# A change to a kernel

A Trainium2 kernel in raw Bass. Each change is traced through the code before it is run; then its result is given, and at the end why.

## The inputs

From the reference program:

~~~python
kernel_name = 'mk_hybrid_d1_jaxref_r8_1c411d'
~~~

The reference program's inputs, by name, type and shape:

~~~text
L0_attn_a_x: float32 [16, 256, 128]
L0_attn_a_W_q: float32 [128, 128]
L0_attn_a_W_k: float32 [128, 128]
L0_attn_a_W_v: float32 [128, 128]
L0_attn_b_qkv_w: float32 [384, 128]
L0_attn_b_qkv_b: float32 [384]
L0_attn_b_out_w: float32 [128, 128]
L0_attn_b_out_b: float32 [128]
L0_ffn_gate_w: float32 [128, 8]
L0_ffn_gate_b: float32 [8]
L0_ffn_sh_w1: float32 [128, 512]
L0_ffn_sh_b1: float32 [512]
L0_ffn_sh_w2: float32 [512, 128]
L0_ffn_sh_b2: float32 [128]
L0_ffn_ew1: float32 [8, 128, 512]
L0_ffn_eb1: float32 [8, 512]
L0_ffn_ew2: float32 [8, 512, 128]
L0_ffn_eb2: float32 [8, 128]
~~~

## The kernel

This version passes the check below. Parts that the changes do not touch are left out, as marked.

~~~python
from contextlib import ExitStack
import concourse.bass as bass
from concourse import mybir
F32 = mybir.dt.float32
F16 = mybir.dt.float16
I32 = mybir.dt.int32
ALU = mybir.AluOpType
ACT = mybir.ActivationFunctionType
AX_X = mybir.AxisListType.X
ds = bass.ds
def build(nc, x, W_q, W_k, W_v, qkv_w, qkv_b, out_w, out_b, gate_w, gate_b, sh_w1, sh_b1, sh_w2,
          sh_b2, ew1, eb1, ew2, eb2, out):
    NBATCH, SEQ, D = x.shape
    P = 128
    T = NBATCH * SEQ // P
    CB = SEQ // P
    E, _, I = ew1.shape
    NE = E + 1
    CH = I // P
    TOPK = 2
    BT = 2
    BR = BT * P
    NBLK = (TOPK * T * P + E * (BR - 1)) // BR
    LOOPED = (NBLK - 3) // 4
    REST = NBLK - 4 * LOOPED
# ... lines 26 to 28 left out
    RW = 2 * D + 2 * E
    ER = T * P + BR
# ... lines 31 to 34 left out
    NG = 4
    GT, GB = T // NG, NBATCH // NG
# ... lines 37 to 42 left out
    XS = 8.0
# ... lines 44 to 58 left out
    with ctx:
        def sb(name, shape, dt):
            return ctx.enter_context(nc.sbuf_tensor(name, shape, dt))
        def sem(name):
            return ctx.enter_context(nc.semaphore(name))
        xres = sb("xres", [P, T, D], F32)
        xn = sb("xn", [P, T, D], F32)
        hl = sb("hl", [P, T, RW], F16)
        xT = sb("xT", [P, T, 2 * P], F16)
# ... lines 68 to 79 left out
        ident16 = sb("ident16", [P, P], F16)
# ... lines 81 to 121 left out
        xg = sb("xg", [P, 4, 2 * BR], F16)
# ... lines 123 to 132 left out
        brow_i = sb("brow_i", [P, NBLK], I32)
# ... lines 134 to 147 left out
        bexp = sb("bexp", [P, NBLK, E], F32)
        bexpf = sb("bexpf", [P, NBLK], F32)
        bexp_i = sb("bexp_i", [P, NBLK], I32)
# ... lines 151 to 153 left out
        ps = ctx.enter_context(nc.psum_tensor("ps", [P, 8, 512], F32))
        rows_dram = nc.dram_tensor("rows0", [T * P, 2 * D], F16, kind="Internal").ap()
        y_dram = nc.dram_tensor("ysorted0", [NT * P, D], F32, kind="Internal").ap()
        region_dram = nc.dram_tensor("rows1", [E * ER + BR, RW], F16, kind="Internal").ap()
        ytok_dram = nc.dram_tensor("ytok1", [TOPK * T * P, D], F32, kind="Internal").ap()
        qk_dram = nc.dram_tensor("qk1", [2, HG, P, 2 * SEQ], F16, kind="Internal")
        erow = gy[:, :, :, :].rearrange("p v u d -> p (v u d)").bitcast(F16)[:, 0:4 * BT * RW].rearrange(
            "p (v t n) -> p v t n", v=4, t=BT)
        shifted = onerow[:, :, :, :, :].rearrange("p u c k n -> p (u c k n)").bitcast(F32)[:, 0:T * E].rearrange(
# ... lines 163 to 168 stand in the diff
            "p (v t n) -> p v t n", v=4, t=BT)[:, :, :, D:D + E]
        pad_dest = pad[:, :].bitcast(I32)[:, D:D + E]
        glog = cum[:, :, :].rearrange("p e t -> p (e t)")[:, 0:3 * GT * E].rearrange("p (t e) -> p t e", e=E)
# ... lines 172 to 190 left out
        ahi, alo = xg[:, 0, 0:SEQ], xg[:, 1, 0:SEQ]
        def part(at, n, dt=F32):
            return scratch[:, at:at + n].bitcast(dt) if dt != F32 else scratch[:, at:at + n]
# ... lines 194 to 197 left out
        grow = part(0, 8 * D, F16).rearrange("p (u n) -> p u n", u=8)
# ... lines 199 to 211 left out
        for at, n, b in ((B2, D, sh_b2), (BV, D, qkv_b[2 * D:3 * D]), (BO, D, out_b), (BQK, D, qkv_b[0:D]),
                         (BQK + D, D, qkv_b[D:2 * D]), (BG, E, gate_b)):
            rows = min(P, n)
# ... lines 215 to 217 left out
        x_in = [sem(f"x_in{g}") for g in range(NG)]
# ... lines 219 to 237 left out
        class Ln:
# ... lines 239 to 242 left out
            rstd = sem("ln_rstd")
            norm = sem("ln_norm")
            hi = sem("ln_hi")
# ... lines 246 to 252 stand in the diff
            stats = sem("n_stats")
            merge = sem("n_merge")
            var = sem("n_var")
# ... lines 256 to 259 left out
            lo = sem("n_lo")
            turned = sem("n_turned")
            xT = sem("n_xT")
        class Post:
# ... lines 264 to 269 left out
            lo = sem("p_lo")
            added = sem("p_added")
            turned = sem("p_turned")
            xT = sem("p_xT")
# ... lines 274 to 283 left out
            table = sem("p_table")
            padded = sem("p_padded")
            load = [sem(f"p_load{v}") for v in range(4)]
# ... lines 287 to 300 left out
        class Moe:
            def __init__(self, r):
                self.ahead = AHEAD[r]
                if r == 0:
# ... lines 305 to 307 left out
                    self.step = sem("m0_step")
# ... lines 309 to 313 left out
                    self.index = sem("m0_index")
                    self.tok = sem("m0_tok")
                    self.rows_out = sem("m0_rows_out")
                    self.rows = [sem(f"m0_rows{u}") for u in range(4)]
                    self.ygath = [sem(f"m0_ygath{u}") for u in range(4)]
                self.up = sem(f"m{r}_up")
                self.gelu = sem(f"m{r}_gelu")
                self.hi = sem(f"m{r}_hi")
# ... lines 322 to 338 stand in the diff
            return ps[:, 2 * (b % 2):2 * (b % 2) + 2, :]
        def gate_bank(b):
# ... lines 341 to 344 left out
        ROOTS = ps[:, 7, 0:2 * CB * 2].rearrange("p (t j) -> p t j", j=2)
        WB = ps[:, 0, :]
# ... lines 347 to 352 stand in the diff
            full = sem("t_full")
            hi = sem("t_hi")
# ... lines 355 to 371 left out
        AT = {"maxima1": 1, "back0": 1, "turn": 2, "QK": 4, "values": 5, "back1": 6, "maxima0": 9, "attn": 9, "out": 12}
# ... lines 373 to 408 left out
        LAST = NBATCH - 1
        def attention(start, body, end):
# ... lines 411 to 421 left out
            at, before = len(first) + len(second), second
            for b in range(NBATCH):
                output, ahead, project = b > 0, b < LAST, b < LAST - 1
                kinds = names(b, output, ahead, project, project)
                group = b // GB + 3 if b % GB == 1 and b < LAST - 2 else None
                split = sum(t <= CB * (b + 2) for t, _ in NEXT)
                body(b, b % 2, Body(b, at, kinds, last_fills(b - 1, before), group, split), output, ahead, project)
                at, before = at + len(kinds), kinds
# ... lines 430 to 433 left out
        TB = [ps[:, u, :].bitcast(F16) for u in range(2)]
        LB = [ps[:, 4 + u, :].bitcast(F16) for u in range(4)]
# ... lines 436 to 442 left out
        def group(ap, g):
            return ap[:, ds(GT * g, GT), :]
# ... lines 445 to 448 left out
        def laid_rows(par, r, last, at=0):
# ... lines 450 to 454 left out
        def block_rows(row):
            return region_dram[ds(row, BR), :].rearrange("(j p) n -> p j n", p=P)
# ... lines 457 to 460 left out
        def two(ap, t):
            return ap[:, ds(2 * t, 2), :]
        @block.sync
        def _(sp):
            sp.dma_start(batches(xrows, 0), batches(xd, 0)).then_inc(x_in[0], 16)
            for i, w in enumerate((W_q, W_k, W_v)):
                sp.dma_start(wnat[:, i, :], w).then_inc(wa_in, 16)
            for g in range(1, NG):
                sp.dma_start(batches(xrows, g), batches(xd, g)).then_inc(x_in[g], 16)
# ... lines 470 to 474 left out
            for at, n, rows, c, b in BIASES:
                sp.dma_start(bnat[0:rows, c:c + n // rows], b).then_inc(bias_in, 16)
# ... lines 477 to 480 left out
            def one(w, e):
                return w[ds(e, 1), :, :].rearrange("a p n -> (a p) n")
# ... lines 483 to 490 left out
            for at, n, rows, c, b in BIASES:
                for r, half in ((0, bhi), (1, blo)):
                    sp.dma_start(bt[r:r + 1, at:at + n], half[0:rows, c:c + n // rows]).then_inc(bias_rows, 16)
# ... lines 494 to 497 left out
            sp.dma_start(block_rows(E * ER), pads()).then_inc(Post.padded, 16)
            for par in range(2):
                sp.dma_start(laid_rows(par, 3, [[1, 2 * SEQ]]), fixed[:, :]).then_inc(fixed_in, 16)
            def store_rows():
                m, l = moe[0], Ln
# ... lines 503 to 518 stand in the diff
                    skip_runtime_bounds_check_because="VectorE kept it within 0 and that")[1]
            def load_blocks():
                sp.wait_ge(Post.table, 1)
                ends = registers(pad_i, 0, E, E * ER - BR)
                for x in range(E):
                    sp.dma_start(block_rows(ends[x]), pads()).then_inc(Post.padded, 16)
                sp.wait_ge(Post.padded, 16 * (E + 1))
# ... lines 526 to 545 stand in the diff
                    sp.dma_start(laid_rows(b % 2, r, [[3 * SEQ, 2], [1, SEQ]]), qkhi[:, b % 2, :]).then_inc(Att.laid, 16)
            def lay_low(b):
                sp.wait_ge(Att.qk, b + 1)
                sp.dma_start(laid_rows(b % 2, 2, [[1, SEQ]]), qklo[:, b % 2, 0:SEQ]).then_inc(Att.laid, 16)
                sp.dma_start(laid_rows(b % 2, 0, [[1, SEQ]], at=SEQ), qklo[:, b % 2, SEQ:2 * SEQ]).then_inc(Att.laid, 16)
# ... lines 551 to 579 left out
            def load_results():
                m = moe[1]
                for u in range(4):
                    sp.wait_ge(m.y_out[u], 16 * BT * len(range(u, NBLK, 4)))
# ... lines 584 to 592 left out
            for first, n in STORES:
                sp.wait_ge(moe[1].last, added(CB * (first + n) // GC))
                sp.dma_start(od[:, ds(first, n), :], xrows[:, ds(first, n), :]).then_inc(stored, 16)
            sp.wait_ge(stored, 16 * len(STORES))
        @block.gpsimd
        def _(pool):
# ... lines 599 to 657 left out
            with pool.Fori(0, E // 2 - 1) as i:
                split_expert(2 * i, 1, 32 * (i + 1))
                split_expert(2 * i + 1, 0, 32 * (i + 2))
            pool.wait_ge(Ln.lo, NG)
            for g in range(NG):
                pool.tensor_tensor(group(xres, g), group(xres, g), group(xn, g), ALU.add).then_inc(Ln.added, 1)
# ... lines 664 to 669 left out
            def moe_rows():
                m = moe[0]
                for u in range(4):
                    pool.sem_inc(m.y_out[u], 16)
# ... lines 674 to 680 stand in the diff
                            pool.wait_ge(m.down, m.ahead + f - 6)
                        pool.indirect_dma_start(grow[:, BT * (f % 4) + t, :], None, rows_dram,
                                                bass.IndirectOffsetOnAxis(ap=tok_i[:, n:n + 1], axis=0))\
                            .then_inc(m.rows[f % 4], 16)
                pool.wait_ge(m.rows_out, 16 * NG)
                for f in range(NBLK):
                    fetch_rows(f)
                for u in range(4):
                    pool.wait_ge(m.y_out[u], 16 * (len(range(u, NBLK, 4)) + 1))
            m0 = moe[0]
            shared = m0.ahead + NBLK
            result = 2 + NBLK + m0.ahead
            RAMP = ((), ((m0.y, result + 1),), ((m0.gelu, shared + 3),), ((m0.y, result + 2),),
                    ((m0.gelu, shared + 4),), ((m0.y, result + 3),), (), ((m0.gelu, shared + 5),),
                    ((Next.lo, 1),), ((Next.turned, 1),), ((Next.xT, 1),), ((Att.full, 1),),
                    ((Att.hi, 1),), ((Att.qk, 1),), ((Next.norm, 2),), ((Next.lo, 2),),
                    ((Next.turned, 2),), ((Next.xT, 2),), ((Att.hi, 2),), ((Att.qk, 2),))
            GATHER_AT = {6: 7, 7: 16, 8: 44, 9: 50, 10: 57, 11: 64, 12: 121, 13: 126, 14: 133, 15: 140}
            BEHIND_ATTENTION = ((Att.prob, 253), (Att.prob, 254), (Att.prob, 255), (Att.prob, 256), (Att.pv, 64), (Att.oT, 32),
                                (Att.attn, 32), (Att.ahi, 16), (Att.alo, 16), (Att.done, 16), (Post.var, NG),
                                (Post.norm, NG), (Post.hi, NG), (Post.lo, NG), (Post.turned, 2), (Post.turned, 4))
# ... lines 702 to 708 left out
            def fetch_y(f):
                for c in range(CB):
                    for k in range(TOPK):
# ... lines 712 to 717 left out
                        pool.indirect_dma_start(gy[:, f % 4, TOPK * c + k, :], None, y_dram,
                                                bass.IndirectOffsetOnAxis(ap=slot_i[:, k, t:t + 1], axis=0))\
                            .then_inc(moe[0].ygath[f % 4], 16)
            def combine(f):
                pool.wait_ge(moe[0].ygath[f % 4], 64 * (f // 4 + 1))
# ... lines 723 to 726 left out
                pool.tensor_tensor(two(xres, f), two(xres, f), y[:, :, 0, :], ALU.add).then_inc(Next.combined, 1)
# ... lines 728 to 734 left out
            def next_rows(g):
                first, n = NEXT[g]
                pool.wait_ge(Next.lo, g)
# ... lines 738 to 746 left out
                pool.tensor_tensor(h[:, :, D:2 * D], xnb, h[:, :, 0:D], ALU.subtract).then_inc(Next.lo, 1)
# ... lines 748 to 754 left out
            def post_lo(g):
                pool.wait_ge(Post.hi, g + 1)
                h = group(hl, g)
                pool.tensor_tensor(h[:, :, D:2 * D], group(xn, g), h[:, :, 0:D], ALU.subtract).then_inc(Post.lo, 1)
# ... lines 759 to 784 left out
            def post_send(first, end):
                g = first // GT
                assert (end - 1) // GT == g
                pool.wait_ge(Post.lo, g + 1)
                pool.wait_ge(Post.slot, max(g, 1))
                for t in range(first, end):
                    for k in range(TOPK):
# ... lines 792 to 795 left out
                        pool.indirect_dma_start(
                            region_dram, bass.IndirectOffsetOnAxis(ap=slot_i[:, k, t:t + 1], axis=0),
                            hl[:, t, :], None).then_inc(moe[0].rows[n % 4], 16)
            def send_results():
                m = moe[1]
                most = pool.to_reg(TOPK * T * P - 1)
                for n in range(NBLK):
                    u = n % 4
                    pool.wait_ge(m.y, 2 + m.ahead + n + 1)
                    for t in range(BT):
                        if t and n + 3 < NBLK:
                            pool.wait_ge(m.up, m.ahead + n + 4)
# ... lines 808 to 815 left out
            pool.wait_ge(moe[0].ygath[1], 64)
# ... lines 817 to 819 left out
            pool.wait_ge(moe[0].last, 2)
            fetch_y(4)
            next_root(2)
            pool.wait_ge(moe[0].y, 2 + NBLK + NS)
            for g in range(3, len(NEXT)):
                first = NEXT[g][0] // CB
                for f in range(first, first + GB):
# ... lines 827 to 829 left out
                    if f + 1 < first + GB:
                        if f < 7:
                            pool.wait_ge(moe[0].last, 2 * (f - 2))
# ... lines 833 to 849 left out
            for g in range(1, NG):
                post_send(GT * g, GT * (g + 1))
            send_results()
        @block.tensor
        def _(pe):
# ... lines 855 to 870 stand in the diff
                        o = GATE[:, E * t:E * (t + 1)]
                        hi, lo = xT[:, t, 0:P], xT[:, t, P:2 * P]
                        mm(o, hi, gws[:, 0, :], True, False)
                        mm(o, hi, gws[:, 1, :], False, False)
# ... lines 875 to 886 stand in the diff
                def turn(b):
                    if b % GB == 0:
                        pe.wait_ge(x_in[b // GB], 16)
                    if b >= 1:
                        pe.wait_ge(Ln.xT, b)
                    for c in range(CB):
                        last = pe.transpose(TURNED_X[:, c * P:(c + 1) * P], xres[:, CB * b + c, :], ident32[:, :])
                    last.then_inc(Ln.turned, 1)
# ... lines 895 to 899 left out
                def other_weights():
                    pe.wait_ge(wnat_in, 5 * 16)
                    pe.wait_ge(Mix.kv, NBATCH - 1)
# ... lines 903 to 905 left out
                def project(b):
                    pe.wait_ge(Ln.xT, b + 1)
# ... lines 908 to 912 left out
                def mean(b):
# ... lines 914 to 917 left out
                    for c in range(CB):
                        at = CB * (b % 2) + c
# ... lines 920 to 943 left out
            def post_turn(o, b):
                pe.wait_ge(Post.lo, b // GB + 1)
                for c in range(CB):
                    for h in range(2):
                        at = c * 2 * P + h * P
                        last = pe.transpose(o[:, at:at + P], hl[:, 2 * b + c, h * D:(h + 1) * D], ident16[:, :])
                return last
            def post_logits(o, b):
                pe.wait_ge(Post.xT, b + 1)
                for c in range(CB):
                    on, t = o[:, E * c:E * (c + 1)], CB * b + c
                    hi, lo = xT[:, t, 0:P], xT[:, t, P:2 * P]
# ... lines 956 to 973 left out
            def moe_blocks(r):
# ... lines 975 to 980 left out
                def up(q, u, e, hi, lo):
# ... lines 982 to 990 left out
                    last.then_inc(m.up, 1)
                def down_routed(n, u, e):
                    pe.wait_ge(m.split, n + 1)
                    pe.wait_ge(m.y, m.ahead + n + 1)
                    for c in range(CH):
                        f = slice(c * D, (c + 1) * D)
                        whi, wlo = w2s[:, ds(e, 1), 0, f], w2s[:, ds(e, 1), 1, f]
                        for k, (h, w) in enumerate(((hhi, whi), (hlo, whi), (hhi, wlo))):
                            for t in range(BT):
                                at = c * BR + t * P
                                last = pe.matmul(YB[u % 2][:, t, :], h[:, u % 2, at:at + P], w,
                                                 start=(c, k, t) == (0, 0, 0), stop=(c, k, t) == (CH - 1, 2, BT - 1),
                                                 skip_group_check=True)
                    last.then_inc(m.down, 1)
                def up_shared(n):
                    up(turn_of(m, n), turn_of(m, n), E, two(xT, n)[:, :, 0:P], two(xT, n)[:, :, P:2 * P])
                def down_shared(n):
# ... lines 1008 to 1010 left out
                    for c in range(CH):
                        for t in range(BT):
                            at = c * BR + t * P
                            pe.matmul(YB[q % 2][:, t, :], h32[:, q % 2, at:at + P], w2f[:, c * D:(c + 1) * D],
                                      start=(c, t) == (0, 0), stop=False, skip_group_check=True)
                    for t in range(BT):
                        last = pe.matmul(YB[q % 2][:, t, :], ones16[:, :], bt[:, B2:B2 + D],
                                         start=False, stop=t == BT - 1, skip_group_check=True)
                    last.then_inc(m.down, 1)
                def number(g, u):
                    pe.wait_ge(m.onehot, g + 1)
                    pe.wait_ge(m.numbered, g + 1)
                    for c in range(4):
                        for k in range(TOPK):
# ... lines 1025 to 1042 stand in the diff
                    down_shared(0)
                    rank()
                    mm(IDX, zero16[:, :], zero16[:, 0:NT], True, False)
                    for n in range(1, m.ahead):
                        if n + 1 < m.ahead:
                            up_shared(n + 1)
                        if 4 <= n < 8:
# ... lines 1050 to 1057 stand in the diff
                def last_group_beside_shared():
                    g = NG - 1
                    pe.wait_ge(Post.xT, GB * g)
                    pe.wait_ge(Att.done, NBATCH)
                    up_shared(0)
                    up_shared(1)
                    for b in range(GB * g, NBATCH):
                        if b >= GB * g + 2:
                            pe.wait_ge(Post.xT, b - 1)
                        post_turn(TB[b % 2], b).then_inc(Post.turned, 1)
                    pe.wait_ge(Post.xT, NBATCH)
                    for b in range(GB * g, NBATCH):
                        last = post_logits(GATE3[:, CB * E * (b - GB * g):], b)
# ... lines 1071 to 1087 left out
                    last_group_beside_shared()
                def experts(n, k):
                    return nc.values_load_multi_w_load_instructions(
# ... lines 1091 to 1114 stand in the diff
                def weigh_loaded(f):
                    pe.wait_ge(*Post.y_landed[f])
                    if f >= NC // 2 + 2:
# ... lines 1118 to 1137 left out
            def next_turn(b):
                pe.wait_ge(Next.lo, b + 1)
# ... lines 1140 to 1144 left out
                last.then_inc(Next.turned, 1)
# ... lines 1146 to 1150 left out
            def turn_ahead(body, b):
                o = attn_fill(body, "turn").bitcast(F16)
                pe.wait_ge(Next.lo, body.split)
                for c in range(CB):
                    for h in range(2):
                        at = c * 2 * P + h * P
# ... lines 1157 to 1162 left out
            def project_on(o, b):
                pe.wait_ge(Next.xT, b + 1)
                hi, lo = two(xT, b)[:, :, 0:P], two(xT, b)[:, :, P:2 * P]
# ... lines 1166 to 1172 left out
            def values(body, b):
                o = attn_fill(body, "values")
                for c in range(CB):
                    t = 2 * b + c
                    hi, lo = xT[:, ds(t, 1), 0:P], xT[:, ds(t, 1), P:2 * P]
# ... lines 1178 to 1308 left out
                turn_back(body, b, 1)
                turn_attn(body, b)
                out_project(body, b)
# ... lines 1312 to 1318 stand in the diff
            attention(attn_start, attn_body, attn_end)
            moe_blocks(1)
        @block.scalar
        def _(act):
            def norm():
                l = Ln
                def scaled_rows(g):
                    act.wait_ge(l.rstd, 3)
                    for t in range(GT * g, GT * (g + 1)):
                        last = act.activation(xn[:, t, :], xres[:, t, :], ACT.Identity, bias=shift[:, t:t + 1],
                                              scale=rstd[:, t:t + 1])
                    last.then_inc(l.by_act, 1)
                def hi(g):
                    if g % 2:
# ... lines 1333 to 1355 stand in the diff
                    act.activation(two(xT32, b), TURNED_X.rearrange("p (c n) -> p c n", c=CB), ACT.Copy)\
                        .then_inc(Ln.xT, 1)
                def deviations():
                    act.wait_ge(Ln.var, 1)
                    act.activation(deviation[:, :], var[:, :], ACT.Sqrt, bias=epsq[:, 0:1], scale=SEQ * SEQ / D)\
                        .then_inc(Ln.by_act, 1)
                def sums(b):
# ... lines 1363 to 1366 left out
                    act.activation(qvs[:, b % 4, :, :, :], bank[:, :, 0:3:2, :], ACT.Copy)
                    for c in range(CB):
                        for j in range(2):
                            at = CB * (b % 2) + c
                            last = act.activation(junk[:, 4 * (b % 2) + 2 * c + j, :], qkv_bank(b, c)[:, j * D:(j + 1) * D],
                                                  ACT.Square, accum_out=ssq[:, b // 2 % 2, at, j:j + 1])
# ... lines 1373 to 1378 left out
                def other_weights():
# ... lines 1380 to 1382 left out
                    act.activation(wbT[:, 0, :], WB, ACT.Copy, scale=WS).then_inc(wT_hi, 1)
# ... lines 1384 to 1386 left out
                act.activation(wa32[:, :], ps[:, 0, 0:3 * D], ACT.Copy).then_inc(wa_made, 1)
                copy_x(2)
                for p in range(NBATCH // 2):
# ... lines 1390 to 1398 left out
                    if p == 1:
                        act.wait_ge(wnat_in, 5 * 16)
                        act.activation(gws[:, 0, :], gstage, ACT.Copy, scale=WS).then_inc(gate_split, 1)
# ... lines 1402 to 1407 left out
            def post_hi(g):
                act.wait_ge(Post.norm, g + 1)
                act.activation(group(hl, g)[:, :, 0:D], group(xn, g), ACT.Copy).then_inc(Post.hi, 1)
            def post_copy(o, b):
                act.activation(two(xT, b), o[:, 0:4 * P].rearrange("p (c f) -> p c f", c=CB), ACT.Copy)\
                    .then_inc(Post.xT, 1)
# ... lines 1414 to 1419 left out
            def post_exp(p):
                act.wait_ge(Post.shifted, p + 1)
                act.activation(part_of(prob, p), part_of(shifted, p), ACT.Exp, scale=1.0 / PS).then_inc(Post.exp, 1)
            def moe_blocks(r):
                m = moe[r]
                if r == 0:
                    act.wait_ge(m.shifted, 1)
                    act.activation(prob[:, :, :], prob[:, :, :], ACT.Exp, scale=1.0 / PS).then_inc(m.exp, 1)
                else:
                    post_std(NG - 1)
                def gelu(q, u, e):
                    act.wait_ge(m.up, q + 1)
                    for c in range(CH):
                        f = slice(c * BR, (c + 1) * BR)
                        last = act.activation(h32[:, u % 2, f], HB[u % 2][:, f], ACT.Gelu_apprx_tanh,
                                              bias=b1T[:, ds(e * CH + c, 1)], scale=1.0 / PS)
                    last.then_inc(m.gelu, 1)
                def gelu_shared(n):
                    q = turn_of(m, n)
                    if m.ahead <= n < m.ahead + 2:
                        act.wait_ge(m.split, NBLK - 1 + n - m.ahead)
# ... lines 1441 to 1443 left out
                def gelu_routed(n, u, e):
                    if isinstance(n, int) and n < 2:
# ... lines 1446 to 1448 left out
                    gelu(m.ahead + n, u, e)
                def experts(n, k):
# ... lines 1451 to 1459 stand in the diff
                    post_hi(NG - 1)
                    gelu_shared(0)
                    for b in range(first, NBATCH):
                        act.wait_ge(Post.turned, b - first + 1)
                        post_copy(TB[b % 2], b)
# ... lines 1465 to 1468 left out
                def number(g):
                    act.wait_ge(m.inblk, g + 1)
                    for c in range(4):
                        last = act.activation(oneblk[:, g % 2, c, :, :], oneblk[:, g % 2, c, :, :], ACT.Copy,
                                              scale=ids_c[:, 4 * g + c:4 * g + c + 1])
# ... lines 1474 to 1479 left out
                        gelu_shared(n)
                if r == 0:
# ... lines 1482 to 1493 stand in the diff
                                   scale=wtop[:, k, ds(T // 2 + t, 1)])
                with act.Fori(1, LOOPED) as i:
# ... lines 1496 to 1510 stand in the diff
            def next_hi(g):
                act.wait_ge(Next.norm, g + 1)
                act.activation(next_group(hl, g)[:, :, 0:D], xnb[:, 0:NEXT[g][1], :], ACT.Copy).then_inc(Next.hi, 1)
            def next_copy(b):
                act.wait_ge(Next.turned, b + 1)
                act.activation(two(xT, b), TB[b][:, 0:4 * P].rearrange("p (c f) -> p c f", c=CB),
                               ACT.Copy).then_inc(Next.xT, 1)
# ... lines 1518 to 1520 left out
            def copy_ahead(body, b):
                _, o = attn_full(body, "turn")
                act.activation(two(xT, b), o.bitcast(F16)[:, 0:4 * P].rearrange("p (c f) -> p c f", c=CB),
                               ACT.Copy).then_inc(Next.xT, 1)
            def qk_hi(body, b):
# ... lines 1526 to 1528 left out
                act.activation(qkhi[:, b % 2, :], o, ACT.Copy).then_inc(Att.hi, 1)
            def max_rows(body, jp):
                _, o = attn_full(body, f"maxima{jp}")
                act.activation(mrow[:, jp, :], o[0:8, 0:SEQ], ACT.Copy, scale=-1.0 / KX).then_inc(Att.mrow, 1)
# ... lines 1533 to 1545 left out
            def sums_out(b, jp):
                act.wait_ge(Att.pv, 4 * b + 2 * jp + 2)
                act.activation(oT[:, jp, :], ps[:, 4, :], ACT.Copy).then_inc(Att.oT, 1)
            def attn_hi(body):
                _, o = attn_full(body, "attn")
                act.activation(ahi, o[:, 0:SEQ], ACT.Copy, scale=XS).then_inc(Att.ahi, 1)
# ... lines 1552 to 1610 left out
        def _(dve):
# ... lines 1612 to 1615 left out
            def tile_stats(b):
                for c in range(CB):
                    last = dve.bn_stats(stats[:, ds(2 * b + c, 1), :], xres[:, ds(2 * b + c, 1), :])
                last.then_inc(Ln.stats, 1)
# ... lines 1620 to 1625 left out
            def merge_moments(n):
                dve.tensor_tensor(mean[:, :], stats[:, :, 1], stats[:, :, 4], ALU.add)
                dve.tensor_tensor(var[:, :], stats[:, :, 2], stats[:, :, 5], ALU.add)
                dve.tensor_tensor(gap[:, :], stats[:, :, 1], stats[:, :, 4], ALU.subtract).then_inc(Ln.merge, 1)
                dve.wait_ge(Ln.merge, 2 * n + 1)
                dve.tensor_scalar(mean[:, :], mean[:, :], 0.5, None, ALU.mult)
                dve.tensor_tensor(gap[:, :], gap[:, :], gap[:, :], ALU.mult).then_inc(Ln.merge, 1)
                dve.wait_ge(Ln.merge, 2 * n + 2)
                dve.scalar_tensor_tensor(var[:, :], gap[:, :], D / 4.0, var[:, :], ALU.mult, ALU.add).then_inc(Ln.var, 1)
            def norm():
                l = Ln
                dve.wait_ge(l.stats, 2 * NBATCH)
# ... lines 1638 to 1643 left out
                def norm_rows(g):
                    for t in range(GT * g, GT * (g + 1)):
                        last = dve.tensor_scalar(xn[:, t, :], xres[:, t, :], mean[:, t:t + 1], rstd[:, t:t + 1],
                                                 ALU.subtract, ALU.mult)
# ... lines 1648 to 1666 stand in the diff
                    dve.tensor_scalar(least[:, :], deviation[:, :], 1e-12 / SEQ, None, ALU.mult).then_inc(Ln.rstd, 1)
                def products(b):
                    dve.wait_ge(Mix.ssq, b + 1)
                    dve.tensor_tensor(kv[:, b % 4, :, :], qkv_banks(b)[:, :, D:2 * D], qvs[:, b % 4, :, 1, :], ALU.mult)\
                        .then_inc(Mix.kv, 1)
                def invert(p):
                    ts = slice(2 * CB * p, 2 * CB * (p + 1))
                    dve.wait_ge(Mix.std, p + 1)
                    if p == 0:
                        dve.wait_ge(Ln.rstd, 1)
# ... lines 1677 to 1701 left out
                for g in range(NG):
                    dve.wait_ge(x_in[g], 16)
# ... lines 1704 to 1707 left out
                dve.wait_ge(Ln.stats, NBATCH)
# ... lines 1709 to 1742 left out
            class Route:
# ... lines 1744 to 1830 left out
                def table():
# ... lines 1832 to 1899 left out
            def moe_blocks(r):
# ... lines 1901 to 2001 left out
                def experts(n, k):
                    return nc.values_load_multi_w_load_instructions(
                        bexp_i[0:1, ds(n, k)], engines=[mybir.EngineType.DVE], min_val=0, max_val=E - 1,
                        skip_runtime_bounds_check_because="VectorE kept it within 0 and E - 1")[1]
# ... lines 2006 to 2027 left out
                def gathered():
# ... lines 2029 to 2031 left out
                    with dve.Fori(0, LOOPED) as i:
                        es = experts(4 * i, 4)
# ... lines 2034 to 2037 left out
                    es = experts(4 * LOOPED, REST)
# ... lines 2039 to 2043 left out
                def scattered():
                    es = experts(0, 1)
# ... lines 2046 to 2048 left out
                    def four(i):
                        es = experts(4 * i, 5)
# ... lines 2051 to 2058 left out
                    es = experts(4 * LOOPED, REST)
# ... lines 2060 to 2300 left out
~~~

## The check

Each version is built for the chip and then run in the instruction-level simulator with its race detector on. The run must end, and the outputs must be finite and agree with the reference within bounds. A version can fail by a data race, a semaphore race, a deadlock, NaN or inf, wrong values, a read of memory that it has not written, or a refusal by the build. The simulator fills memory that was never written with NaN and refuses most reads of bytes that still belong to an earlier tile.

## Change 1, to the kernel above

~~~diff
--- before.py
+++ after.py
@@ -163,6 +163,7 @@
             "p (t e) -> p t e", t=T)
         bdone = onerow[:, :, :, :, :].rearrange("p u c k n -> p (u c k n)").bitcast(F32)[
             :, T * E:T * E + NBLK * E].rearrange("p (n e) -> p n e", n=NBLK)
+        hlc = hl[:, :, :].rearrange("p t n -> p (t n)")[:, 0:T * 2 * D].rearrange("p (t n) -> p t n", t=T)
         hl_dest = hl[:, :, :].rearrange("p t n -> p (t n)").bitcast(I32).rearrange(
             "p (t n) -> p t n", t=T)[:, :, D:D + E]
         erow_dest = gy[:, :, :, :].rearrange("p v u d -> p (v u d)").bitcast(I32)[:, 0:2 * BT * RW].rearrange(
@@ -246,7 +247,6 @@
             lo = sem("ln_lo")
             turned = sem("ln_turned")
             xT = sem("ln_xT")
-            xTv = sem("ln_xTv")
             added = sem("ln_added")
         class Next:
             combined = sem("n_combined")
@@ -322,17 +322,9 @@
                 self.split = sem(f"m{r}_split")
                 self.down = sem(f"m{r}_down")
                 self.y = sem(f"m{r}_y")
-                self.turn = sem(f"m{r}_turn")
-                self.xg = sem(f"m{r}_xg")
                 self.y_out = [sem(f"m{r}_y_out{u}") for u in range(4)]
                 self.half = sem(f"m{r}_half")
                 self.last = sem(f"m{r}_last")
-        VBATCH = (NBATCH - 7, NBATCH - 5, NBATCH - 3, NBATCH - 1)
-        SBATCH = [b for b in range(NBATCH) if b not in VBATCH]
-        def copied(b):
-            if b in VBATCH:
-                return Ln.xTv, VBATCH.index(b) + 1
-            return Ln.xT, NBATCH + SBATCH.index(b) + 1
         def qkv_bank(b, c):
             return ps[:, 2 * (b % 2) + c, :]
         def qkv_banks(b):
@@ -347,6 +339,13 @@
         B1 = ps[:, 1, 0:NE * CH]
         wb32 = yst[:, 0:2, :, :].rearrange("p u t d -> p (u t d)")
         moe = [Moe(r) for r in range(2)]
+        xg_laid = [sem(f"xg_laid{u}") for u in range(4)]
+        def gathered_rows(n, u):
+            return xg_laid[u], 16 * BT * (n // 4 + 1)
+        def loaded_rows(n, u):
+            return xg_laid[u], 16 * BT * len(range(u, NBLK, 4)) + 16 * (n // 4 + 1)
+        def turned_rows(u):
+            return xg[:, u, :].rearrange("p (h r) -> p h r", h=2)
         def landed(n):
             return moe[0].rows[n % 4], 16 * (BT * len(range(n % 4, NBLK, 4)) + n // 4 + 1)
         class Att:
@@ -503,16 +502,26 @@
                 rows = rows_dram.rearrange("(t p) n -> p t n", p=P)
                 for g in range(NG):
                     sp.wait_ge(l.lo, g + 1)
-                    sp.dma_start(group(rows, g), group(hl, g)[:, :, 0:2 * D]).then_inc(m.rows_out, 16)
+                    sp.dma_start_transpose(group(xT, g).rearrange("p t (h r) -> p (t h) r", h=2),
+                                           group(hlc, g).rearrange("p t n -> p (t n)")).then_inc(x_in[g], 16)
+                    sp.dma_start(group(rows, g), group(hlc, g)).then_inc(m.rows_out, 16)
                 ys = y_dram.rearrange("(n k p) d -> p n k d", p=P, k=BT)
                 def store(n, u):
                     sp.wait_ge(m.y, 2 + m.ahead + n + 1)
                     sp.dma_start(ys[:, ds(n, 1), :, :], yst[:, u:u + 1, :, :]).then_inc(m.y_out[u], 16)
-                with sp.Fori(0, LOOPED) as i:
-                    for u in range(4):
-                        store(4 * i + u, u)
-                for u in range(REST):
-                    store(4 * LOOPED + u, u)
+                def lay(n, u, i):
+                    if n >= 4:
+                        sp.wait_ge(m.up, m.ahead + n - 3)
+                    sp.wait_ge(m.rows[u], 16 * BT * (i + 1))
+                    for t in range(BT):
+                        sp.dma_start_transpose(turned_rows(u)[:, :, t * P:(t + 1) * P], grow[:, BT * u + t, :])\
+                            .then_inc(xg_laid[u], 16)
+                for u in range(4):
+                    lay(u, u, 0)
+                for n in range(NBLK):
+                    if n + 4 < NBLK:
+                        lay(n + 4, n % 4, n // 4 + 1)
+                    store(n, n % 4)
             def registers(tile, n, k, most):
                 return nc.values_load_multi_w_load_instructions(
                     tile[0:1, ds(n, k)], engines=[mybir.EngineType.SP], min_val=0, max_val=most,
@@ -526,20 +535,15 @@
                 for n in range(TOPK * T - 4, TOPK * T):
                     sp.wait_ge(*landed(n))
                 def fetch(n, v, row):
-                    if not (isinstance(n, int) and n < 4):
-                        sp.wait_ge(moe[1].turn, n - 3)
+                    if n >= 4:
+                        sp.wait_ge(moe[1].up, moe[1].ahead + n - 3)
                         sp.wait_ge(Post.didx, n - 3)
-                    sp.dma_start(erow[:, v, :, :], block_rows(row)).then_inc(Post.load[v], 16)
-                rows = registers(brow_i, 0, 4, E * ER)
-                for v in range(4):
-                    fetch(v, v, rows[v])
-                with sp.Fori(1, LOOPED) as i:
-                    rows = registers(brow_i, 4 * i, 4, E * ER)
-                    for v in range(4):
-                        fetch(4 * i + v, v, rows[v])
-                rows = registers(brow_i, 4 * LOOPED, REST, E * ER)
-                for v in range(REST):
-                    fetch(4 * LOOPED + v, v, rows[v])
+                    sp.dma_start_transpose(turned_rows(v), region_dram[ds(row, BR), 0:2 * D]).then_inc(xg_laid[v], 16)
+                    sp.dma_start(erow[:, v, :, 2 * D:RW], block_rows(row)[:, :, 2 * D:RW]).then_inc(Post.load[v], 16)
+                for n in range(NBLK):
+                    if n % 4 == 0:
+                        rows = registers(brow_i, n, min(4, NBLK - n), E * ER)
+                    fetch(n, n % 4, rows[n % 4])
             def lay_high(b):
                 sp.wait_ge(Att.hi, b + 1)
                 for r in range(2):
@@ -674,7 +678,7 @@
                 pool.wait_ge(m.tok, 1)
                 def fetch_rows(f):
                     if f >= 4:
-                        pool.wait_ge(m.turn, f - 3)
+                        pool.wait_ge(*gathered_rows(f - 4, f % 4))
                     for t in range(BT):
                         n = BT * f + t
                         if t and f > 6:
@@ -855,16 +859,7 @@
             def mm(o, a, b, start, stop):
                 return pe.matmul(o, a, b, start=start, stop=stop)
             pe.wait_ge(const_made, 1)
-            def norm_turns():
-                l = Ln
-                def turn(b, u, g):
-                    pe.wait_ge(l.lo, g + 1)
-                    for c in range(CB):
-                        for h in range(2):
-                            o = c * 2 * P + h * P
-                            last = pe.transpose(LB[u][:, o:o + P],
-                                                hl[:, 2 * b + c, h * D:(h + 1) * D], ident16[:, :])
-                    last.then_inc(l.turned, 1)
+            def norm_logits():
                 def logits(b):
                     for c in range(CB):
                         t = 2 * b + c
@@ -875,12 +870,9 @@
                         mm(o, lo, gws[:, 0, :], False, False)
                         last = mm(o, cXS[:, 0:P], bt[:, BG:BG + E], False, True)
                     return last
-                for b in range(GB):
-                    turn(b, b, 0)
                 for b in range(NBATCH):
-                    pe.wait_ge(*copied(b))
-                    if b + GB < NBATCH:
-                        turn(b + GB, b % GB, b // GB + 1)
+                    if b % GB == 0:
+                        pe.wait_ge(x_in[b // GB], 2 * 16)
                     last = logits(b)
                 last.then_inc(moe[0].logits, 1)
             def mix():
@@ -1025,18 +1017,6 @@
                             last = mm(IDX, onerow[:, u, c, k, :], oneblk[:, u, c, k, :], False, False)
                     last.then_inc(m.index, 1)
                 pe.wait_ge(ewt_used, 1)
-                def turn(n, u, i):
-                    if r == 0:
-                        pe.wait_ge(m.rows[u], 16 * BT * (i + 1))
-                    else:
-                        pe.wait_ge(Post.load[u], 16 * (i + 1))
-                    for h in range(2):
-                        for t in range(BT):
-                            o = h * BR + t * P
-                            f = slice(h * D, (h + 1) * D)
-                            last = pe.transpose(TB[u % 2][:, o:o + P],
-                                                grow[:, BT * u + t, f] if r == 0 else erow[:, u, t, f], ident16[:, :])
-                    last.then_inc(m.turn, 1)
                 def inverse_beside_shared():
                     up_shared(0)
                     up_shared(1)
@@ -1050,8 +1030,6 @@
                             number(2 * n - 7, 1)
                         if n == 7:
                             mm(IDX, zero16[:, :], zero16[:, 0:NT], False, True).then_inc(m.index, 1)
-                        if n == m.ahead - 1:
-                            turn(0, 0, 0)
                         down_shared(n)
                         if 3 <= n < 7:
                             number(2 * n - 6, 0)
@@ -1091,24 +1069,19 @@
                         bexp_i[0:1, ds(n, k)], engines=[mybir.EngineType.PE], min_val=0, max_val=E - 1,
                         skip_runtime_bounds_check_because="VectorE kept it within 0 and E - 1")[1]
                 def up_routed(n, u, e):
-                    pe.wait_ge(m.xg, n + 1)
+                    pe.wait_ge(*(gathered_rows if r == 0 else loaded_rows)(n, u))
                     up(m.ahead + n, u, e, xg[:, u, 0:BR], xg[:, u, BR:2 * BR])
-                if r == 1:
-                    turn(0, 0, 0)
-                turn(1, 1, 0)
                 pe.wait_ge(ewt_used, NE)
+                pe.wait_ge(*((m.tok, 1) if r == 0 else (Post.table, 1)))
                 es = list(experts(0, 4))
                 up_routed(0, 0, es[0])
-                turn(2, 2, 0)
                 up_routed(1, 1, es[1])
                 for n in range(NBLK):
                     if n + 2 < NBLK:
                         up_routed(n + 2, (n + 2) % 4, es[(n + 2) % 8])
-                    if n + 3 < NBLK:
-                        turn(n + 3, (n + 3) % 4, (n + 3) // 4)
-                        if (n + 3) % 4 == 0:
-                            at = (n + 3) % 8
-                            es[at:at + 4] = experts(n + 3, min(4, NBLK - n - 3))
+                    if n + 3 < NBLK and (n + 3) % 4 == 0:
+                        at = (n + 3) % 8
+                        es[at:at + 4] = experts(n + 3, min(4, NBLK - n - 3))
                     down_routed(n, n % 4, es[n % 8])
                     if n + 2 >= NBLK:
                         up_shared(m.ahead + n + 2 - NBLK)
@@ -1312,7 +1285,7 @@
             mix()
             pe.wait_ge(gate_split, 2)
             pe.wait_ge(bias_rows, 2 * 16 * len(BIASES))
-            norm_turns()
+            norm_logits()
             moe_blocks(0)
             pe.wait_ge(slots_made, 1)
             pe.wait_ge(moe[0].y, 2 + NBLK + NS)
@@ -1333,23 +1306,15 @@
                         act.wait_ge(l.by_act, g // 2 + 3)
                     else:
                         act.wait_ge(l.norm, g // 2 + 1)
-                    act.activation(group(hl, g)[:, :, 0:D], group(xn, g), ACT.Copy, scale=XS).then_inc(l.hi, 1)
-                def copy_out(b):
-                    act.wait_ge(l.turned, NBATCH + b + 1)
-                    act.activation(two(xT, b), LB[b % GB][:, 0:4 * P].rearrange("p (c f) -> p c f", c=CB),
-                                   ACT.Copy).then_inc(l.xT, 1)
+                    act.activation(group(hlc, g)[:, :, 0:D], group(xn, g), ACT.Copy, scale=XS).then_inc(l.hi, 1)
                 act.wait_ge(l.var, 2)
                 act.activation(rstd[:, :], var[:, :], ACT.Sqrt, bias=eps[:, 0:1], scale=1.0 / D).then_inc(l.by_act, 1)
                 scaled_rows(1)
                 hi(0)
                 hi(1)
                 scaled_rows(3)
-                for g in range(2, NG):
-                    hi(g)
-                    for b in range(GB * (g - 2), GB * (g - 1)):
-                        copy_out(b)
-                for b in SBATCH[2 * GB:]:
-                    copy_out(b)
+                hi(2)
+                hi(3)
             def mix():
                 def copy_x(b):
                     act.wait_ge(Ln.turned, b + 1)
@@ -1451,9 +1416,6 @@
                     return nc.values_load_multi_w_load_instructions(
                         bexp_i[0:1, ds(n, k)], engines=[mybir.EngineType.Activation], min_val=0, max_val=E - 1,
                         skip_runtime_bounds_check_because="VectorE kept it within 0 and E - 1")[1]
-                def copy_out(n, u):
-                    act.wait_ge(m.turn, n + 1)
-                    act.activation(xg[:, u, :], TB[u % 2][:, 0:2 * BR], ACT.Copy).then_inc(m.xg, 1)
                 act.activation(warm[:, :], eps[:, 0:1], ACT.Gelu_apprx_tanh)
                 def last_group_beside_shared():
                     first = GB * (NG - 1)
@@ -1482,12 +1444,10 @@
                     inverse_beside_shared()
                 else:
                     last_group_beside_shared()
-                copy_out(0, 0)
-                copy_out(1, 1)
+                act.wait_ge(*((m.tok, 1) if r == 0 else (Post.table, 1)))
                 es = experts(0, 4)
                 gelu_routed(0, 0, es[0])
                 for u in range(1, 4):
-                    copy_out(u + 1, (u + 1) % 4)
                     gelu_routed(u, u, es[u])
                 def weight_diagonal(k, t):
                     act.activation(wdiag[:, k, ds(t, 1), :].rearrange("p a d -> p (a d)"), ident32[:, :], ACT.Copy,
@@ -1496,15 +1456,12 @@
                     es = experts(4 * i, 4)
                     for u in range(4):
                         n = 4 * i + u
-                        copy_out(n + 1, (u + 1) % 4)
                         gelu_routed(n, u, es[u])
                         if r == 1:
                             weight_diagonal(u % 2, 2 * (i - 1) + u // 2)
                 es = experts(4 * LOOPED, REST)
                 for u in range(REST):
                     n = 4 * LOOPED + u
-                    if u + 1 < REST:
-                        copy_out(n + 1, u + 1)
                     gelu_routed(n, u, es[u])
                 for n in range(m.ahead, NS):
                     gelu_shared(n)
@@ -1648,19 +1605,13 @@
                     last.then_inc(l.norm, 1)
                 def lo(g):
                     dve.wait_ge(l.hi, g + 1)
-                    h = group(hl, g)
+                    h = group(hlc, g)
                     dve.scalar_tensor_tensor(h[:, :, D:2 * D], group(xn, g), XS, h[:, :, 0:D],
                                              ALU.mult, ALU.subtract).then_inc(l.lo, 1)
-                def copy_out(b):
-                    dve.wait_ge(l.turned, NBATCH + b + 1)
-                    dve.tensor_copy(two(xT, b), LB[b % GB][:, 0:4 * P].rearrange("p (c f) -> p c f", c=CB))\
-                        .then_inc(l.xTv, 1)
                 norm_rows(0)
                 norm_rows(2)
                 for g in range(NG):
                     lo(g)
-                for b in VBATCH:
-                    copy_out(b)
             def mix():
                 def scales():
                     dve.wait_ge(Ln.by_act, 1)
~~~

### Trace

1. The diff, hunk by hunk.
- `hlc` is a dense [P, T, 2D] view over the first bytes of `hl`.
- `Ln.xTv`, `m.turn`, `m.xg`, `VBATCH`, `SBATCH` and `copied` go. `xg_laid[0..3]`, `gathered_rows`, `loaded_rows` and `turned_rows` are new.
- SP `store_rows`: per group, a DMA transpose from `hlc` to `xT` increments `x_in[g]`, then rows are stored. `lay` transposes `grow` to `xg`. The loop is unrolled.
- SP `load_blocks`: a transpose goes from `region_dram` to `xg`. `erow` receives only columns 2D:RW.
- Pool `fetch_rows` waits on `gathered_rows` in place of `m.turn`.
- PE loses its norm and block turns. `logits` waits for `x_in`, `up_routed` waits for `xg_laid`, and `experts` waits for `m.tok` or `Post.table`.
- ACT loses both `copy_out`s, writes `hlc`, and gains the same table wait. DVE loses `copy_out` and `lo` writes `hlc`.

2. Sizes. Waits such as `(Att.done, 16)` and `(Att.oT, 32)` fit NBATCH = 16, and the tiling gives CB = 2, T = 32, GT = 8, GB = 4, D = P = 128. If E = 8, then NBLK = (8192 + 2040)//256 = 39, LOOPED = 9, REST = 3. The argument below uses the 39 only as an example. Semaphores: five go and four come, so the count shrinks.

3. Does the norm transpose put features where `logits` reads them? The input is `group(hlc, g)` flattened to [128, 2048], with column t·256 + h·128 + p. The output is `xT` viewed as [128, 16, 128] with block (t h), so block 2t+h, partition p, element r holds input row r, column (2t+h)·128 + p. `logits` reads `xT[:, t, 0:P]` as hi and `P:2P` as lo, which matches. The dtype is F16, the partition count is 128, the destination is SBUF and the issuer is SP. These meet the DMA-transpose constraints in the Trainium skill's "DMA: Bandwidth & Descriptors".

4. Can the input miss bytes? ACT `hi(g)` writes `group(hlc, g)[:, :, 0:D]`. DVE `lo(g)` waits `l.hi, g + 1` and writes D:2D, then increments `l.lo`. SP waits `l.lo, g + 1`. Group 0 needs 1 and group 3 needs 4. Both halves are written under the dense name, and the row store reads `hlc` also.

5. Does the dense view collide with the old stride later? `next_hi` and `next_rows` write `hl` at stride RW, so a group can cover bytes of more than one dense group. Those writes follow `Next.norm`, hence combine, hence `fetch_y`. Pool passed `m.rows_out, 16 * NG` before its first row fetch, so all four stores are complete. PE passed `x_in[g], 2 * 16` for every g before `moe[0].logits`, on which routing rests. All readers of the dense bytes have finished. Post columns 2D:RW are the `hl_dest` words; their writer is left out, and they hold per-token destinations of the second round.

6. `x_in[g]` is reused: 16 from the input load, 32 after the transpose. Could an early `>= 16` wait be satisfied by the transpose? The transpose is issued after `Ln.lo`, which follows `l.stats, 2 * NBATCH`, which follows the input. The 16 is always from the load. The 32 needs both DMAs in full, and the first is long complete. A partial sum cannot reach it.

7. `xT` write after read. During `mix`, ACT writes `two(xT32, b)` and PE reads it in `project`. `xT32` is `xn`, so these are not accesses to `xT`; SP writes `xT` after `Ln.lo`. Does `Ln.lo` cover the last `project`? DVE `norm` waits for statistics of residual rows that include every batch's mixed result, which follows PE's projections, consumed through `Mix.ssq` and `Mix.kv`. PE matmuls complete in program order. The path closes on the printed dependencies, though the mean lines are left out.

8. Round 0 `lay`. The initial calls lay(0..3, u, 0) wait `m.rows[u] >= 32`. Each issues t = 0, 1, transposing `grow[:, 2u+t, :]` [128, 256] to `turned_rows(u)[:, :, t*P:(t+1)*P]` [128, 2, 128]. An element lands at h·256 + t·128 + r. The removed turn used `o = h * BR + t * P`, the same place, and `up_routed` passes 0:BR and BR:2BR.

9. Counts. Block 0 waits `xg_laid[0] >= 32`, block 4 waits 64, block 20 waits 192 and block 38 waits `xg_laid[2] >= 320`. The two DMAs of one block share a semaphore, but only their joint total reaches the waited value. Can block n+4's increments mix in? `lay(n + 4)` waits `m.up >= m.ahead + n + 1`, which is the increment of `up_routed(n)`, itself behind `gathered_rows(n)`. There is no mixing.

10. `grow` reuse. Pool `fetch_rows(f)` waits `gathered_rows(f - 4, f % 4)`, so the transposes have read slot u before the gather writes it. `lay(f)` then waits `16 * BT * (f//4 + 1)`. For f = 4 it is 64, reached only after two rounds of two gathers. Both directions are closed.

11. Is there a cycle in the new SP order, `lay(n+4)` before `store(n)`? At n = 0, lay(4) needs up_routed(0) and gather 4, which needs lay(0). At n = 20, lay(24) needs up_routed(20) and gather 24. Pool's middle wait is `m.down >= m.ahead + 18`, meaning routed block 17. `yst` has four slots, so y(17) needs store(13), already issued. up_routed(20) is issued before down_routed(19) and needs lay(20), already issued, and hidden-slot releases of earlier blocks. Block 35 onward has no lay. No cycle appears.

12. Round 1. Base for slot u is 32·10 = 320 (u = 0..2) or 32·9 = 288 (u = 3), and each fetch adds 16. Block 0 waits 336, block 3 waits 304 and block 38 waits 320 + 160 = 480. These equal the increments. `fetch(n)` waits `moe[1].up >= ahead + n - 3`, the completion of `up_routed(n - 4)`, which closes the write after read on `xg`. `Post.didx, n - 3` guards `erow`'s destination columns.

13. Does the DRAM transpose fit? Input [256, 256] with row pitch RW goes to output [128, 2, 256], giving h·256 + r: the wanted layout. Rows are written by `post_send` and pads; SP waits `Post.padded` and `landed` before the fetches. The row start is a register; whether the builder accepts that for a transpose is not stated, and no printed rule forbids it. `erow` columns 0:2D lose their writer, and their only printed reader, the PE turn, is gone too.

14. `xg` also serves as `ahi` and `alo` in attention. Round 1 fetches follow `Post.table`, which needs all tokens routed after `Att.done`. Attention's writes come after round 0's routed ups. Both sides are ordered.

15. Lost waits for `bexp_i`. PE and ACT used to inherit `m.tok` through pool's gathers and `Post.table` through SP's loads. Both now wait on them directly before `experts(0, 4)`. The inherited guarantee was no stronger for `bexp_i`.

16. Transpose streams. Two streams transposing together would corrupt both; here every DMA transpose is issued from SP, and pool's gathers do not transpose. PSUM: removing turns frees TB and LB uses. `logits` writes GATE only after `x_in` reaches 32, behind `Ln.lo` and so behind mix's readers. ACT's `hi(2)` and `hi(3)` need only norm counts 2 and by_act 4.

17. Weighing. No fault was found. The riskiest new access is the SP transpose into `xg` while PE may still read a slot, closed by `sp.wait_ge(m.up, m.ahead + n - 3)` and its round 1 twin. What remains uncertain is the builder's acceptance of a register-addressed DRAM transpose and the left-out aliases of `hl` and `xT`. The version is expected to pass.

Verdict before the run: it passes the check (chance of passing: 73 in 100).

### Result

The version passed the check. It also gave the right result on a Trainium2 chip.

## Why change 1 passed

A near version failed with a data race:

~~~text
RaceCondition: Single-core race (core 0)
READ(bexp_i) without proper synchronization with prior op WRITE(bexp_i) which is DVE instruction #250, but this READ is only synchronized with DVE instructions through #246.
Prior Instruction I-17772 : DVE TensorScalarPtr wait:S[m0_step]>=28 out=[dt.int32@bexp_i_set:[[39, 128], [1, 39]]] in=[dt.float32@bexpf_set:[[39, 128], [1, 39]], 7] op0=AluOpType.min reverse0=False op1=AluOpType.bypass reverse1=False apply_transpose=False is_tensor_scalar_addr=False is_scalar_tensor_tensor=False is_tensor_tensor_scan=False negate_second_output=False  update:S[m0_step]++1
[cut]
~~~

From that version to this one (the hunks that bear on the fault; 3 others are left out):

~~~diff
--- before.py
+++ after.py
@@ -1083,4 +1073,5 @@
                     up(m.ahead + n, u, e, xg[:, u, 0:BR], xg[:, u, BR:2 * BR])
                 pe.wait_ge(ewt_used, NE)
+                pe.wait_ge(*((m.tok, 1) if r == 0 else (Post.table, 1)))
                 es = list(experts(0, 4))
                 up_routed(0, 0, es[0])
@@ -1454,4 +1445,5 @@
                 else:
                     last_group_beside_shared()
+                act.wait_ge(*((m.tok, 1) if r == 0 else (Post.table, 1)))
                 es = experts(0, 4)
                 gelu_routed(0, 0, es[0])
~~~

Removing the block turns and `copy_out` also removed the waits that ordered ACT's first read of `bexp_i` in round 0. Before the change, PE's `turn` waited on `m.rows[u]`, which pool increments only after `pool.wait_ge(m.tok, 1)`. ACT followed through `m.turn`. In round 1, SP's loads came after `sp.wait_ge(Post.table, 1)`.

Now `up_routed` waits for `xg_laid` only after `es = list(experts(0, 4))` has loaded registers from `bexp_i`. That wait comes too late for the load. The added `act.wait_ge(*((m.tok, 1) if r == 0 else (Post.table, 1)))` orders ACT's load in round 0; the same line with `pe.wait_ge` stands before PE's.

In the hunks shown, the near version lacks these two lines and differs in nothing else. Its message reports a READ of `bexp_i` synchronized with DVE only through #246, while the write is #250, I-17772. That write updates `m0_step`, so this is round 0. The message does not name the reader; ACT is likely.

The three other hunks between the two versions are not shown and are given as not bearing on the fault. The deciding rule comes from the message and the code: a read by another engine needs a wait that covers the producing write. The DVE lines that increment `m.tok` are not printed; the pass supports their coming after #250.

The trace in hindsight. The forecast was right. Step 15 decided it: it listed the lost waits and noted that both engines now wait directly, though step 17 ranked `xg` as the riskiest access.

Step 11 is false in "Block 35 onward has no lay": blocks 35 to 38 are laid on trips 31 to 34; only trips from n = 35 issue none. Recounted and correct: 39 blocks (the message shows 39 too), waits 32, 64, 192 and 320, bases 320 and 288, final 480, and `m.ahead + 18`.

Steps 5, 7, 14 and 16 rested partly on left-out lines. The pass, on simulator and chip, settles step 13's doubt about a register-addressed transpose. The chip's right result adds support for the layout and for the ordering of transposes, without proving every schedule.

To carry over. When a change removes a copy or transpose stage, list what its waits also ordered, such as register loads from an index table. Check that before each such load its engine has passed a wait that covers the producing write, not only the wait in the consumer called afterwards.
